# Two AdaLN transformer layers with attention and gated or routed feed-forward

A Trainium2 kernel in raw Bass, and a series of changes to it. Each change is traced through the code, then its result is given.

The kernel runs two transformer layers over 2048 tokens, the first with causal and the second with full attention, and every engine goes through the same Python list `walk` and executes its own items from it. Items of the kinds in `IN_SLOT` alternate between two PSUM bank pairs, 3 and 4 or 5 and 6; `s_fill` and `s_free` count fills and drains for each pair. Attention scores go through banks 0 to 2, `exps` on ScalarE writes them to `probs`, and `values` accumulates four heads in bank 7 at partitions 0, 32, 64 and 96. The row maxima are found ahead of time: `max` blocks are reduced on VectorE, `mp` splits the maximum into two parts, `mt` transposes them, and `place` copies them by DMA into `rows`, so the score matmul subtracts them. Semaphores such as `s_e`, `s_p`, `s_pv`, `s_oc`, `s_mp` and `s_mrow` order these stages.

## The inputs

The reference program's inputs, by name, type and shape:

~~~text
L0_attn_x: float32 [1, 2048, 256]
L0_attn_q_w: float32 [256, 256]
L0_attn_q_b: float32 [256]
L0_attn_k_w: float32 [256, 256]
L0_attn_k_b: float32 [256]
L0_attn_v_w: float32 [256, 256]
L0_attn_v_b: float32 [256]
L0_attn_o_w: float32 [256, 256]
L0_attn_o_b: float32 [256]
L0_ffn_gate_w: float32 [704, 256]
L0_ffn_up_w: float32 [704, 256]
L0_ffn_down_w: float32 [256, 704]
L0_ffn_gate_s: float32 [704]
L0_ffn_up_s: float32 [704]
L0_ffn_down_s: float32 [256]
L0_c: float32 [1, 256]
L0_wmod: float32 [256, 1536]
L1_attn_wq: float32 [256, 256]
L1_attn_bq: float32 [256]
L1_attn_wk: float32 [256, 256]
L1_attn_bk: float32 [256]
L1_attn_wv: float32 [256, 256]
L1_attn_bv: float32 [256]
L1_attn_wo: float32 [256, 256]
L1_attn_bo: float32 [256]
L1_ffn_gate_w: float32 [8, 256]
L1_ffn_shared_wg: float32 [352, 256]
L1_ffn_shared_wu: float32 [352, 256]
L1_ffn_shared_wd: float32 [256, 352]
L1_ffn_exp_wg: float32 [8, 176, 256]
L1_ffn_exp_wu: float32 [8, 176, 256]
L1_ffn_exp_wd: float32 [8, 256, 176]
L1_c: float32 [1, 256]
L1_wmod: float32 [256, 1536]
~~~

## The kernel

This version passes the check below. Parts that the changes do not touch are left out, as marked.

~~~python
from contextlib import ExitStack
import numpy as np
import concourse.bass as bass
from concourse import mybir
F32 = mybir.dt.float32
F16 = mybir.dt.float16
BF16 = mybir.dt.bfloat16
ALU = mybir.AluOpType
ACT = mybir.ActivationFunctionType
AX = mybir.AxisListType
P = 128
T = 2048
D = 256
KD = D // P
NT = T // P
CH = 512
NCH = T // CH
TPC = CH // P
H = 16
HD = D // H
HG = 4
NG = H // HG
HP = HG // 2
NU = NCH * NG
GF = HG * HD
VW = HD + 1
ROW_PARTS = (0, 0, 1)
COL_PARTS = (0, 1, 0)
C0 = 2
M0 = C0 + HD * len(ROW_PARTS)
KM = M0
KS = M0 + 2
BIG = 2048.0
LEAD = 6
SCALES = (HD ** -0.5, D ** -0.5)
EPS = 1e-5
NE = 8
FE = 176
F0 = 704
F1 = NE * FE + 2 * FE
FS = (F0, F1)
NC = tuple(-(-f // P) for f in FS)
RC = NE * FE // P
NLAY = 2
CAUSAL = (True, False)
ROUTE = ((0, 3 * NT // 4), (3 * NT // 4, NT))
def fsize(layer, c):
    return min(P, FS[layer] - P * c)
def steps_of(y, n):
    return TPC * (n // NG + 1) if CAUSAL[y] else NT
def first_step(y, n):
    return sum(steps_of(y, m) for m in range(n))
S0 = [0, first_step(0, NU), first_step(0, NU) + first_step(1, NU)]
def chunks_of(y, n):
    return n // NG + 1 if CAUSAL[y] else NCH
def pairs_of(y, n):
    return [("max", y, n, hp, r, q) for hp in range(HP) for r in range(TPC) for q in range(chunks_of(y, n))]
def placed_at(y, n):
    return max(first_step(y, n) - LEAD, first_step(y, n - 1)) if n else 0
def attention_walk(y, done):
    out = []
    todo = [[b for b in pairs_of(y, n) if b not in done] for n in range(NU)]
    total = first_step(y, NU)
    given = [[] for _ in range(total)]
    ready = {}
    out += todo[0] + [("mp", y, 0)]
    out += todo[1][:4] + [("mt", y, 0), ("place", y, 0)] + todo[1][4:] + [("mp", y, 1)]
    ready[0] = 1
    for n in range(2, NU):
        lo, hi = placed_at(y, n - 1), placed_at(y, n)
        for m, blk in enumerate(todo[n]):
            given[lo + (hi - lo) * m // len(todo[n])].append(blk)
        given[hi - 1].append(("mp", y, n))
        ready[hi] = n
    for n in range(NU):
        steps = steps_of(y, n)
        for k in range(steps):
            s = first_step(y, n) + k
            work = given[s]
            half = (len(work) + 1) // 2
            m, j = (n, k - 1) if k else (n - 1, steps_of(y, n - 1) - 1 if n else 0)
            out.append(("sc", y, s, n, k, 0))
            out += work[:half]
            out.append(("sc", y, s, n, k, 1))
            out += work[half:]
            if s:
                out += [("pv", y, s - 1, m, j, z) for z in range(2)]
            if s and k == 0:
                out.append(("oc", y, n - 1))
            if k == 0 and n and n + 3 < NU:
                out.append(("rows", y, n + 3))
            if s in ready:
                out += [("mt", y, ready[s]), ("place", y, ready[s])]
            if k == 1 and n:
                out.append(("ft", y, n - 1))
            if n and n % NG == 0:
                i = n // NG - 1
                if k == 2:
                    out.append(("bt", y, i))
                if k == 3:
                    out.append(("op", y, i))
                if k == 4:
                    out.append(("st", 2 * y + 1, i))
                if k == 5:
                    out.append(("nm", 2 * y + 1, i))
                if k == 6:
                    out.append(("ln", 2 * y + 1, i))
    out += [("pv", y, total - 1, NU - 1, steps_of(y, NU - 1) - 1, z) for z in range(2)] + [("oc", y, NU - 1)]
    return out
def tail(y, k):
    i = NCH - 1
    return [("ft", y, NU - 1), ("bt", y, i), ("op", y, i), ("st", 2 * y + 1, i), ("nm", 2 * y + 1, i), ("ln", 2 * y + 1, i)][k]
def early_blocks():
    return [[b for n in range(HG) for b in pairs_of(1, n) if b[5] == q] for q in range(NCH)]
def ffn0_walk():
    out = []
    early = early_blocks()
    done = []
    def blocks(q, count):
        for _ in range(count):
            out.append(early[q].pop(0))
            done.append(out[-1])
    def next_rows(tc):
        return [("qk", 1, tc, 0), ("qk", 1, tc, 1), ("keys", 1, tc)]
    for c in range(NC[0]):
        out.extend([("hid", 0, 0, c), tail(0, c)])
    for tc in range(1, NCH):
        p = tc - 1
        after = {0: [("v", 1, p - 1)] if p else [], 1: [("dn", 0, p), ("st", 2, p)], 2: [("nm", 2, p)], 3: [("ln", 2, p)], 4: [], 5: next_rows(p)}
        for c in range(NC[0]):
            out.append(("hid", 0, tc, c))
            out.extend(after[c])
            if (tc, c) == (1, 5):
                out.extend([("rows", 1, n) for n in range(NG)])
            if tc == 2:
                blocks(0, 1 if c >= 1 else 0)
            if tc == 3:
                blocks(0, 2)
    p = NCH - 1
    out.extend([("v", 1, p - 1), ("dn", 0, p), ("st", 2, p)])
    blocks(0, 2)
    out.append(("nm", 2, p))
    blocks(1, 3)
    out.append(("ln", 2, p))
    blocks(1, 3)
    out.extend(next_rows(p))
    blocks(1, 2)
    out.append(("v", 1, p))
    blocks(1, 6)
    return out, done
def ffn1_walk():
    shared, routed = list(range(RC, NC[1])), list(range(RC))
    out = [("lg", 0)]
    for m, (tc, c) in enumerate([(tc, c) for tc in range(2) for c in shared]):
        out.append(("hid", 1, tc, c))
        out.append(tail(1, m))
        if m == 0:
            out.append(("rt", 0))
        if m == 4:
            out += [("rw", tc) for tc in range(NCH - 1)]
    def spread(tc, chunks):
        seq = []
        for c in chunks:
            if c < RC and c % 2 == 0:
                seq.append(("we", tc, c // 2))
            seq.append(("hid", 1, tc, c))
        return seq
    first = spread(0, routed)
# ... lines 169 to 171 left out
    for tc in range(2, NCH):
        seq = spread(tc, shared + routed)
        out += seq[:2] + [("dn", 1, tc - 1)] + seq[2:]
    out.append(("dn", 1, NCH - 1))
    return out
def prologue_walk():
    out = [("cv",), ("st", 0, 0), ("nm", 0, 0), ("st", 0, 1), ("mod", 0), ("ln", 0, 0), ("nm", 0, 1), ("st", 0, 2)]
    out += [("qk", 0, 0, 0), ("qk", 0, 0, 1), ("keys", 0, 0), ("ln", 0, 1), ("gates", 0), ("wo", 0), ("v", 0, 0), ("nm", 0, 2)]
    out += [("st", 0, 3), ("rows", 0, 0), ("rows", 0, 1), ("rows", 0, 2), ("rows", 0, 3)]
    out += [("qk", 0, 1, 0), ("qk", 0, 1, 1), ("keys", 0, 1), ("ln", 0, 2), ("v", 0, 1), ("nm", 0, 3)]
    out += [("mod", 1), ("xb", 0, 0), ("xb", 0, 1), ("xb", 0, 2), ("xb", 0, 3)]
    out += [("qk", 0, 2, 0), ("qk", 0, 2, 1), ("keys", 0, 2), ("ln", 0, 3), ("v", 0, 2), ("gates", 1)]
    out += [("qk", 0, 3, 0), ("qk", 0, 3, 1), ("keys", 0, 3), ("v", 0, 3)]
    return out
def whole_walk():
    middle, done = ffn0_walk()
    return (prologue_walk() + attention_walk(0, []) + [("load", 1)] + [("wd", 0)] + middle + [("wo", 1)]
            + [("xb", 1, tc) for tc in range(NCH)] + attention_walk(1, done) + [("load", 2), ("wd", 1)] + ffn1_walk())
IN_SLOT = ("mod", "ln", "qk", "v", "max", "mt", "ft", "bt", "op", "hid", "dn", "we", "lg", "rw")
def adaln_two_layers(nc, a):
    ctx = ExitStack()
    with ctx:
        def sb(name, shape, dt=F32):
            return ctx.enter_context(nc.sbuf_tensor(name, shape, dt))
        def sem(name):
            return ctx.enter_context(nc.semaphore(name))
        KW = H // 2 * T // 2
        x_sb = sb("x_sb", [P, NT, D])
        key_region = sb("key_region", [P, 2 * KW])
        v_region = sb("v_region", [P, NT * H * VW])
        row_region = sb("row_region", [P, 2 * NG * HP * CH // 2])
        probs = sb("probs", [P, 2, HG, CH])
        hT = sb("hT", [P, KD, T])
        attn_region = sb("attn_region", [P, 2 * KD * CH])
# ... lines 206 to 248 left out
        WM = KD * 6 * D
        wmod = [key_region[:, KW + y * WM:KW + (y + 1) * WM].rearrange("p (k n) -> p k n", k=KD) for y in range(NLAY)]
        stage0 = KW + 2 * NC[0] * CH
        SW = KD * CH
# ... lines 253 to 267 left out
        def take(n):
            ro[0] += n
            return row_region[:, ro[0] - n:ro[0]]
# ... lines 271 to 280 left out
        psum = ctx.enter_context(nc.psum_tensor("psum", [P, 8, CH], F32))
        parts = nc.dram_tensor("parts", (2, 2, D, T), F16, kind="Internal").ap()
# ... lines 283 to 327 left out
        def filled(*item):
            return s_fill[slot[item] % 2], slot[item] // 2 + 1
        def drained(*item):
            return s_free[slot[item] % 2], slot[item] // 2 + 1
        def bank_of(item):
            return 3 + 2 * (slot[item] % 2)
        def bank(b):
            return psum[:, b, :]
        def both(b):
            return psum[:, b:b + 2, :].rearrange("p a n -> p (a n)")
        def rows_loaded(y, n):
            i = n // NG
            return 128 * (i + 1) if y == 0 else 128 * NCH + 128 + 96 * i
        def xh_buf(q, tc):
            return 1 if q % 2 else tc % 2
        def last_hid(tc):
            return [it for it in walk if it[0] == "hid" and it[1] == 0 and it[2] == tc][-1]
        block = ctx.enter_context(nc.Block())
        @block.sync
        def _(sp):
            def load_attn(y):
                for dst, name in ((w_row, "w_row"), (w_col, "w_col"), (w_v, "w_v")):
                    sp.dma_start(dst[:, :, :], a[f"{name}{y}"].rearrange("(k p) n -> p k n", p=P)).then_inc(s_wattn, 16)
                sp.dma_start(w_o[:, :, :], a[f"w_o{y}"].rearrange("(k p) n -> p k n", p=P)).then_inc(s_wattn, 16)
                sp.dma_start(b_row[:, :], a[f"b_row{y}"]).then_inc(s_wattn, 16)
                sp.dma_start(b_col[:, :], a[f"b_col{y}"]).then_inc(s_wattn, 16)
                sp.dma_start(b_v[:, :], a[f"b_v{y}"].partition_broadcast(P)).then_inc(s_wattn, 16)
                sp.dma_start(b_o[:, :], a[f"b_o{y}"].partition_broadcast(P)).then_inc(s_wattn, 16)
            def load_ffn(y):
                for i, name in enumerate(("w_gate", "w_up")):
                    sp.dma_start(up_gate[y][i], a[f"{name}{y}"].rearrange("(k p) n -> p k n", p=P)).then_inc(s_wffn, 16)
            def load_down(y):
                full = FS[y] // P
                sp.dma_start(down[y][:, 0:full, :], a[f"w_down{y}"][0:full * P, :].rearrange("(c p) d -> p c d", p=P)).then_inc(s_wdown, 16)
                sp.dma_start(down[y][0:FS[y] - full * P, full, :], a[f"w_down{y}"][full * P:FS[y], :]).then_inc(s_wdown, 16)
            def store_parts(y, tc, side):
                k = nth["qk", y, tc, side]
                sp.wait_ge(*drained("qk", y, tc, side))
                for f in range(KD):
                    sp.dma_start(parts[side, :, f * P:(f + 1) * P, tc * CH:(tc + 1) * CH].rearrange("k f t -> f k t"),
                                 stage[(k - 1) % 2][:, f, :, :]).then_inc(s_part[(k - 1) % 2], 16)
            def load_rows(y, n):
                i, g = n // NG, n % NG
                if n >= NG:
                    sp.wait_ge(s_e, HG * (S0[y] + first_step(y, n - NG + 1)))
                for par in range(2):
                    if y == 0 or i == 0:
                        sp.dma_start(rows[64 * par:64 * par + C0, g, :, :],
                                     a[f"row_const{y}"][:, :, i * CH:(i + 1) * CH]).then_inc(s_row[g], 16)
                    for k, part in enumerate(ROW_PARTS):
                        src = parts[0, part, g * GF:(g + 1) * GF, i * CH:(i + 1) * CH].rearrange(
                            "(h r c) t -> r c h t", r=2, c=HD)[par]
                        lo = 64 * par + C0 + HD * k
                        sp.dma_start(rows[lo:lo + HD, g, :, :], src).then_inc(s_row[g], 16)
            def load_keys(y, q):
                for b in range(2):
                    sp.wait_ge(s_part[b], 16 * nth["qk", y, q, 1])
                if y and q == 0:
                    sp.wait_ge(s_e, HG * S0[1])
                tok = slice(q * CH, (q + 1) * CH)
                for par in range(2):
                    for k, part in enumerate(COL_PARTS):
                        src = parts[1, part, :, tok].rearrange("(h r c) t -> r c h t", r=2, c=HD)[par]
                        lo = 64 * par + C0 + HD * k
                        sp.dma_start(keys[lo:lo + HD, :, tok], src).then_inc(s_key[q], 16)
            def place_maximum(y, n):
                sp.wait_ge(*drained("mt", y, n))
                for h in range(HG):
                    lo = 64 * (h % 2) + M0
                    sp.dma_start(rows[lo:lo + 2, n % NG, h // 2, :], mrow_t[32 * h:32 * h + 2, :]).then_inc(s_mrow, 16)
            def load_x(tc):
                sp.dma_start(x_sb[:, tc * TPC:(tc + 1) * TPC, :],
                             a["x"][tc * CH:(tc + 1) * CH, :].rearrange("(t p) d -> p t d", p=P)).then_inc(s_x[tc], 16)
            def load_wmod(y):
                sp.dma_start(wmod[y], a[f"wmod{y}"].rearrange("(k p) n -> p k n", p=P)).then_inc(s_wmod[y], 16)
# ... lines 403 to 421 left out
            for it in walk:
# ... lines 423 to 436 left out
                elif it == ("load", 2):
                    sp.wait_ge(s_pv, S0[2])
                    load_down(1)
                elif it[0] == "mp" and it[1:] == (1, 2):
# ... lines 441 to 448 left out
        def _(pool):
            chain = [0]
            def link(ins):
                chain[0] += 1
                ins.then_inc(s_pool, 1)
                pool.wait_ge(s_pool, chain[0])
            def reciprocal_root(q, tc):
                j = nth["st", q, tc] - 1
                pool.wait_ge(s_mv, j + 1)
                if j:
                    pool.wait_ge(s_rstd, j)
                link(nc.gpsimd.tensor_scalar(vare[:, :], mv[:, j % 2, :, 1], EPS, None, ALU.add))
                if j >= 2:
                    pool.wait_ge(s_xh, j - 1)
                nc.gpsimd.tensor_tensor(rstd[:, j % 2, :], vare[:, :], half[:, :], ALU.pow).then_inc(s_rstd, 1)
            def scale_wo(y):
                pool.wait_ge(s_mod, y + 1)
                pool.wait_ge(s_wattn, 128 * (y + 1))
                for g in range(KD):
                    link(nc.gpsimd.tensor_tensor(w_o[:, g, :], w_o[:, g, :], gab[:, y, 0:D], ALU.mult))
                nc.gpsimd.tensor_tensor(b_o[:, :], b_o[:, :], gab[:, y, 0:D], ALU.mult).then_inc(s_wo, 1)
                pool.wait_ge(s_wo, y + 1)
            def add_bias(y, tc):
                pool.wait_ge(s_xh, nth["nm", 2 * y, tc])
                for t in range(TPC * tc, TPC * tc + TPC):
                    ins = nc.gpsimd.tensor_tensor(x_sb[:, t, :], x_sb[:, t, :], b_o[:, :], ALU.add)
                ins.then_inc(s_xb, 1)
            def scale_down(y):
                pool.wait_ge(s_wdown, 32 * (y + 1))
                if y == 0:
                    pool.wait_ge(s_const, 16 * 11)
                    link(nc.gpsimd.tensor_tensor(gab[:, y, D:2 * D], gab[:, y, D:2 * D], down_s[:, :], ALU.mult))
                for c in range(NC[y]):
                    f = fsize(y, c)
                    ins = nc.gpsimd.tensor_tensor(down[y][0:f, c, :], down[y][0:f, c, :], gab[0:f, y, D:2 * D], ALU.mult)
                ins.then_inc(s_wd, 1)
# ... lines 485 to 495 left out
        def _(pe):
            def open_slot(item):
                k = slot[item]
                if k >= 2:
                    pe.wait_ge(s_free[k % 2], k // 2)
                return bank_of(item)
            def modulation(item):
# ... lines 503 to 506 left out
                for i, col in enumerate((2, 5)):
                    for k in range(KD):
                        pe.matmul(bank(b)[:, i * D:(i + 1) * D], csb[:, y * KD + k, :],
                                  wmod[y][:, k, col * D:(col + 1) * D], start=(k == 0), stop=(k == KD - 1))
                for i in range(8):
                    col = (0, 1, 3, 4)[i // 2] * D + (i % 2) * P
                    for k in range(KD):
                        mm = pe.matmul(bank(b + 1)[:, i:i + 1], wmod[y][:, k, col:col + P],
                                       cs[:, y * KD + k:y * KD + k + 1], start=(k == 0), stop=(k == KD - 1))
                mm.then_inc(filled(*item)[0], 1)
            def ln(item):
                q, tc = item[1:]
                b = open_slot(item)
                pe.wait_ge(s_xh, nth["nm", q, tc])
                for c in range(KD):
                    for t in range(TPC):
                        mm = pe.transpose(bank(b + c)[:, t * P:(t + 1) * P], xh[:, xh_buf(q, tc), t, c * P:(c + 1) * P], ident[:, :])
                mm.then_inc(filled(*item)[0], 1)
            def project(item):
                y, tc, side = item[1:]
                b = open_slot(item)
                pe.wait_ge(s_wattn, 128 * (y + 1))
                pe.wait_ge(*drained("ln", 2 * y, tc))
                w = (w_row, w_col)[side]
                for f in range(KD):
                    for k in range(KD):
                        mm = pe.matmul(bank(b + f), w[:, k, f * P:(f + 1) * P], hT[:, k, tc * CH:(tc + 1) * CH],
                                       start=(k == 0), stop=(k == KD - 1))
                mm.then_inc(filled(*item)[0], 1)
            def value(item):
                y, tc = item[1:]
                b = open_slot(item)
                pe.wait_ge(s_wattn, 128 * (y + 1))
                pe.wait_ge(*drained("ln", 2 * y, tc))
                for r in range(TPC):
                    t = TPC * tc + r
                    for k in range(KD):
                        mm = pe.matmul(both(b)[:, r * D:(r + 1) * D], hT[:, k, t * P:(t + 1) * P], w_v[:, k, :],
                                       start=(k == 0), stop=(k == KD - 1))
                mm.then_inc(filled(*item)[0], 1)
            def max_pair(item):
# ... lines 548 to 552 left out
                pe.wait_ge(s_kc, 64)
                last = CAUSAL[y] and q == i
                w = (r + 1) * P if last else CH
                for par in range(2):
                    at = slice(64 * par, 64 * par + KM)
                    mm = pe.matmul(bank(b + par)[:, 0:w], rows[at, g, hp, r * P:(r + 1) * P],
                                   keys[at, g * HP + hp, q * CH:q * CH + w], start=True, stop=not last)
                if last:
                    for z in range(2):
                        for par in range(2):
                            at = slice(64 * par, 64 * par + 64)
                            mm = pe.matmul(bank(b + par)[:, w - P:w], eye2[at, z, :], neg_m[at, z, :], start=False, stop=(z == 1))
                mm.then_inc(filled(*item)[0], 1)
            def max_transpose(item):
                b = open_slot(item)
                pe.wait_ge(s_mp, nth["mp", item[1], item[2]])
                for r in range(TPC):
                    mm = pe.matmul(bank(b)[:, r * P:(r + 1) * P], mp[:, r * HG:(r + 1) * HG, :].rearrange("p h c -> p (h c)"),
                                   identh[:, :], start=True, stop=True)
                mm.then_inc(filled(*item)[0], 1)
            def scores(y, s, n, jt, hp):
                i, g = n // NG, n % NG
                if jt == 0 and hp == 0:
                    pe.wait_ge(s_mrow, 64 * (y * NU + n + 1))
                off = max(0, jt - TPC * i) * P if CAUSAL[y] else 0
                diag = CAUSAL[y] and jt >= TPC * i
                e = HG * (S0[y] + s) + 2 * hp
                for par in range(2):
                    if e + par >= 3:
                        pe.wait_ge(s_p, e + par - 2)
                    at = slice(64 * par, 64 * par + KS)
                    mm = pe.matmul(bank((e + par) % 3)[:, off:CH], keys[at, g * HP + hp, jt * P:(jt + 1) * P],
                                   rows[at, g, hp, off:CH], start=True, stop=not diag)
                    if not diag:
                        mm.then_inc(s_e, 1)
                if diag:
                    for z in range(2):
                        for par in range(2):
                            at = slice(64 * par, 64 * par + 64)
                            mm = pe.matmul(bank((e + par) % 3)[:, off:off + P], eye2[at, z, :], neg_e[at, z, :],
                                           start=False, stop=(z == 1))
                            if z == 1:
                                mm.then_inc(s_e, 1)
            def values(y, s, n, jt, z):
                i, g = n // NG, n % NG
                off = max(0, jt - TPC * i) * P if CAUSAL[y] else 0
                lo, hi = (max(off, z * CH // 2), (z + 1) * CH // 2) if jt else (0, CH * (1 - z))
                if z == 0:
                    pe.wait_ge(s_p, HG * (S0[y] + s + 1))
                if jt == 0 and z == 0:
                    pe.wait_ge(*drained("v", y, (NCH - 1) if not CAUSAL[y] else i))
                    if y * NU + n:
                        pe.wait_ge(s_oc, y * NU + n)
                if lo < hi:
                    for h in range(HG):
                        mm = pe.matmul(psum[32 * h:32 * h + VW, 7, lo:hi], v_sb[:, jt, g * HG + h, :],
                                       probs[:, (S0[y] + s) % 2, h, lo:hi], start=(jt == 0),
                                       stop=(z == 1 and jt == steps_of(y, n) - 1))
                    if z == 1 or jt == 0:
                        mm.then_inc(s_pv, 1)
            def sums_transpose(item):
                b = open_slot(item)
                pe.wait_ge(s_oc, nth["oc", item[1], item[2]])
                for t in range(TPC):
                    mm = pe.transpose(bank(b)[:, t * P:(t + 1) * P], out_sb[:, t * P:(t + 1) * P], ident[:, :])
                mm.then_inc(filled(*item)[0], 1)
            def back_transpose(item):
                y, i = item[1:]
                b = open_slot(item)
                pe.wait_ge(*drained("ft", y, NG * i + NG - 1))
                for f in range(KD):
                    for t in range(TPC):
                        mm = pe.transpose(bank(b + f)[:, t * P:(t + 1) * P], attn_n[:, t, f * P:(f + 1) * P], ident[:, :])
                mm.then_inc(filled(*item)[0], 1)
            def output(item):
                y, i = item[1:]
                b = open_slot(item)
                pe.wait_ge(*drained("bt", y, i))
                pe.wait_ge(s_wo, y + 1)
                for t in range(TPC):
                    for f in range(KD):
                        mm = pe.matmul(both(b)[:, t * D:(t + 1) * D], attn_t[:, f, t * P:(t + 1) * P], w_o[:, f, :],
                                       start=(f == 0), stop=(f == KD - 1))
                mm.then_inc(filled(*item)[0], 1)
            def hidden(item):
                y, tc, c = item[1:]
                b = open_slot(item)
                f = fsize(y, c)
                tok = slice(tc * CH, (tc + 1) * CH)
                pe.wait_ge(s_wffn, 32 * (y + 1))
                pe.wait_ge(*drained("ln", 2 * y + 1, tc))
                for d in range(KD):
                    mm = pe.matmul(psum[0:f, b, :], up_gate[y][0][:, d, c * P:c * P + f], hT[:, d, tok],
                                   start=(d == 0), stop=(d == KD - 1))
                mm.then_inc(s_g, 1)
                for d in range(KD):
                    mm = pe.matmul(psum[0:f, b + 1, :], up_gate[y][1][:, d, c * P:c * P + f], hT[:, d, tok],
                                   start=(d == 0), stop=(d == KD - 1))
                mm.then_inc(filled(*item)[0], 1)
            def spread_weights(item):
                tc, c2 = item[1:]
                b = open_slot(item)
                pe.wait_ge(*drained("rw", tc))
                for c in range(2 * c2, min(2 * c2 + 2, RC)):
                    mm = pe.matmul(bank(b + c % 2), esel[:, c, :], wT[0:3 * NE, tc * CH:(tc + 1) * CH], start=True, stop=True)
                mm.then_inc(filled(*item)[0], 1)
            def down_product(item):
                y, tc = item[1:]
                b = open_slot(item)
                pe.wait_ge(s_wd, y + 1)
                for it in [it for it in walk if it[0:3] == ("hid", y, tc)][-2:]:
                    pe.wait_ge(*drained(*it))
                for r in range(TPC):
                    for c in range(NC[y]):
                        f = fsize(y, c)
                        mm = pe.matmul(both(b)[:, r * D:(r + 1) * D], hid[y][tc % 2][0:f, c, r * P:(r + 1) * P],
                                       down[y][0:f, c, :], start=(c == 0), stop=(c == NC[y] - 1))
                mm.then_inc(filled(*item)[0], 1)
            def logits(item):
                lo, hi = ROUTE[item[1]]
                b = open_slot(item)
                pe.wait_ge(*drained("ln", 3, hi // TPC - 1))
                for t in range(lo, hi):
                    for k in range(KD):
                        mm = pe.matmul(bank(b)[:, t * NE:(t + 1) * NE], hT[:, k, t * P:(t + 1) * P], gate_w[:, k, :],
                                       start=(k == 0), stop=(k == KD - 1))
                mm.then_inc(filled(*item)[0], 1)
            def router_transpose(item):
                tc = item[1]
                b = open_slot(item)
                pe.wait_ge(s_rp, 2 if tc == NCH - 1 else 1)
                for r in range(TPC):
                    mm = pe.matmul(psum[0:3 * NE, b, r * P:(r + 1) * P],
                                   r_p[:, tc * TPC + r, :, :].rearrange("p k e -> p (k e)"), identb[:, :], start=True, stop=True)
                mm.then_inc(filled(*item)[0], 1)
            pe.wait_ge(s_ident, 16)
            for it in walk:
# ... lines 690 to 695 left out
                elif it[0] == "v":
                    value(it)
                elif it[0] == "max":
                    if it[1:3] == (0, 0) and it[3:] == (0, 0, 0):
                        pe.wait_ge(s_const, 16 * 11)
                    max_pair(it)
                elif it[0] == "mt":
                    max_transpose(it)
                elif it[0] == "sc":
                    scores(*it[1:])
                elif it[0] == "pv":
                    values(*it[1:])
                elif it[0] == "ft":
# ... lines 709 to 724 left out
        def _(act):
# ... lines 726 to 742 left out
            def high_parts(item):
                y, tc, side = item[1:]
                k = nth[item]
                act.wait_ge(*filled(*item))
                if k > 2:
                    act.wait_ge(s_part[(k - 1) % 2], 32 * ((k - 1) // 2))
                for f in range(KD):
                    nc.scalar.activation(stage[(k - 1) % 2][:, f, 0, :], bank(bank_of(item) + f), ACT.Identity,
                                         bias=(b_row, b_col)[side][:, f:f + 1]).then_inc(s_h, 1)
            def exps(y, s, n, jt, hp):
                i = n // NG
                off = max(0, jt - TPC * i) * P if CAUSAL[y] else 0
                if s == 0 and y == 0 and hp == 0:
                    act.wait_ge(s_mod, NLAY)
                if S0[y] + s >= 2 and hp == 0:
                    act.wait_ge(s_pv, S0[y] + s - 1)
                for par in range(2):
                    e = HG * (S0[y] + s) + 2 * hp + par
                    act.wait_ge(s_e, e + 1)
                    nc.scalar.activation(probs[:, (S0[y] + s) % 2, 2 * hp + par, off:CH], psum[:, e % 3, off:CH],
                                         ACT.Exp, scale=SCALES[y]).then_inc(s_p, 1)
            def copy_maximum(item):
                act.wait_ge(*filled(*item))
                if nth[item] > 1:
                    act.wait_ge(s_mrow, 64 * (nth[item] - 1))
                nc.scalar.activation(mrow_t[:, :], bank(bank_of(item)), ACT.Identity).then_inc(drained(*item)[0], 1)
            def copy_out(item):
                y, n = item[1:]
                act.wait_ge(s_pv, S0[y] + first_step(y, n + 1))
                if nth[item] > 1:
                    u = nth[item] - 2
                    act.wait_ge(*filled("ft", u // NU, u % NU))
                nc.scalar.activation(out_sb[:, :], bank(7), ACT.Identity).then_inc(s_oc, 1)
            def copy_features(item):
                y, i = item[1:]
                act.wait_ge(*filled(*item))
                if i:
                    act.wait_ge(*filled("ln", 2 * y + 1, i - 1))
                elif y:
                    act.wait_ge(*filled("ln", 2, NCH - 1))
                else:
                    act.wait_ge(*filled("ln", 0, NCH - 1))
                nc.scalar.activation(attn_t[:, :, :].rearrange("p k t -> p (k t)"), both(bank_of(item)), ACT.Identity).then_inc(
                    drained(*item)[0], 1)
            def silu(item):
# ... lines 788 to 790 left out
                if k > 2:
                    before = [it for it in walk if it[0] == "hid"][k - 3]
                    if before[1] == 1 and before[3] < RC:
                        act.wait_ge(s_ut, [it for it in walk if it[0] == "hid" and it[1] == 1 and it[3] < RC].index(before) + 1)
                    else:
                        act.wait_ge(*drained(*before))
                nc.scalar.activation(sil[k % 2][0:f, :], psum[0:f, bank_of(item), :], ACT.Silu,
                                     scale=gate_s[0:f, c:c + 1] if y == 0 else 1.0).then_inc(s_sil, 1)
            def copy_weights(item):
                k = nth[item]
                act.wait_ge(*filled(*item))
                if k > 2:
                    tc, c2 = [it for it in walk if it[0] == "we"][k - 3][1:]
                    act.wait_ge(*drained("hid", 1, tc, min(2 * c2 + 1, RC - 1)))
                n = min(2, RC - 2 * item[2])
                nc.scalar.activation(wx[k % 2][:, 0:n, :], psum[:, bank_of(item):bank_of(item) + n, :], ACT.Identity).then_inc(
                    drained(*item)[0], 1)
            def router_exp(item):
                lo, hi = ROUTE[item[1]]
                act.wait_ge(*filled(*item))
                nc.scalar.activation(r_s[:, lo:hi, :], bank(bank_of(item))[:, lo * NE:hi * NE].rearrange("p (t e) -> p t e", e=NE),
                                     ACT.Exp, scale=-1.0).then_inc(drained(*item)[0], 1)
            for it in walk:
                if it[0] == "ln":
                    ln(it)
                elif it[0] == "qk":
                    high_parts(it)
                elif it[0] == "sc":
                    exps(*it[1:])
                elif it[0] == "mt":
                    copy_maximum(it)
                elif it[0] == "oc":
                    copy_out(it)
                elif it[0] == "bt":
                    copy_features(it)
                elif it[0] == "hid":
                    silu(it)
                elif it[0] == "we":
                    copy_weights(it)
                elif it[0] == "lg":
                    router_exp(it)
        @block.vector
        def _(dve):
            chain = [0]
            def link(ins):
                chain[0] += 1
                ins.then_inc(s_dve, 1)
                dve.wait_ge(s_dve, chain[0])
            V = nc.vector
            def silu_of_c():
                link(V.memset(mp[:, :, :], 0.0))
                link(V.memset(v_sb[:, :, :, HD], 1.0))
                link(V.memset(bank(7), 0.0))
                dve.wait_ge(s_ce, 1)
                link(V.tensor_scalar(ce[:, :], ce[:, :], 1.0, None, ALU.add))
                link(V.reciprocal(ce[:, :], ce[:, :]))
                link(V.tensor_tensor(cs[:, :], ce[:, :], c_sb[:, :], ALU.mult))
                for k in range(2 * KD):
                    ins = V.tensor_copy(csb[:, k, :], cs[:, k:k + 1].to_broadcast([P, P]))
                ins.then_inc(s_cs, 1)
            def shifts(item):
                y, b = item[1], bank_of(item)
                dve.wait_ge(*filled(*item))
                link(V.tensor_copy(gab[:, y, :], bank(b)))
                V.tensor_copy(modc[:, y, :], bank(b + 1)[:, 0:8]).then_inc(drained(*item)[0], 1)
                dve.wait_ge(*drained(*item))
                for i in (2, 6):
                    ins = V.tensor_scalar(modc[:, y, i:i + 2], modc[:, y, i:i + 2], 1.0, None, ALU.add)
                ins.then_inc(s_modc, 1)
            def gates(y):
                g = gab[:, y, :]
                link(V.tensor_scalar(gtmp[:, 0, :], g, 0.0, 2.0, ALU.is_ge, ALU.mult))
                link(V.scalar_tensor_tensor(gtmp[:, 1, :], g, -1.0, g, ALU.mult, ALU.max))
                link(V.tensor_scalar(gtmp[:, 1, :], gtmp[:, 1, :], 0.25, None, ALU.max))
                V.scalar_tensor_tensor(g, gtmp[:, 0, :], -1.0, gtmp[:, 1, :], ALU.add, ALU.mult).then_inc(s_mod, 1)
            def stats_of(q, tc):
                j = nth["st", q, tc] - 1
                if q == 0:
                    dve.wait_ge(s_x[tc], 16)
                elif q % 2 == 1:
                    dve.wait_ge(*drained("op", q // 2, tc))
                else:
                    dve.wait_ge(*drained("dn", 0, tc))
                for t in range(TPC):
                    ins = V.bn_stats(stats[:, t, :], x_sb[:, tc * TPC + t, :])
                link(ins)
                if j >= 2:
                    dve.wait_ge(s_xh, j - 1)
                    dve.wait_ge(s_rstd, j - 1)
                for t in range(TPC):
                    ins = V.bn_aggr(mv[:, j % 2, t, :], stats[:, t, :])
                ins.then_inc(s_mv, 1)
# ... lines 883 to 896 left out
            def low_parts(item):
                y, tc, side = item[1:]
                k = nth[item]
                for f in range(KD):
                    dve.wait_ge(s_h, KD * (k - 1) + f + 1)
                    ins = V.scalar_tensor_tensor(stage[(k - 1) % 2][:, f, 1, :], bank(bank_of(item) + f),
                                                 (b_row, b_col)[side][:, f:f + 1], stage[(k - 1) % 2][:, f, 0, :],
                                                 ALU.add, ALU.subtract)
                ins.then_inc(drained(*item)[0], 1)
            def value(item):
                y, tc = item[1:]
                dve.wait_ge(*filled(*item))
                V.tensor_tensor(v_sb[:, TPC * tc:TPC * tc + TPC, :, 0:HD],
                                both(bank_of(item)).rearrange("p (t h c) -> p t h c", t=TPC, h=H),
                                b_v[:, :].rearrange("p (h c) -> p h c", h=H).unsqueeze(1).to_broadcast([P, TPC, H, HD]),
                                ALU.add).then_inc(drained(*item)[0], 1)
            def normalise(item):
                y, n = item[1:]
                g, b = n % NG, bank_of(item)
                if g == 0 and n:
                    dve.wait_ge(*filled("bt", y, n // NG - 1))
                elif g == 0:
                    dve.wait_ge(*filled("ln", 2 * y, NCH - 2))
                dve.wait_ge(*filled(*item))
                sums = bank(b).rearrange("p (t h c) -> p t h c", t=TPC, h=HG)
                link(V.reciprocal(rden[:, :, :], sums[:, :, :, HD]))
                V.tensor_tensor(attn_n[:, :, g * GF:(g + 1) * GF].rearrange("p t (h c) -> p t h c", h=HG),
                                sums[:, :, :, 0:HD], rden[:, :, :].unsqueeze(3).to_broadcast([P, TPC, HG, HD]),
                                ALU.mult).then_inc(drained(*item)[0], 1)
                dve.wait_ge(*drained(*item))
            def add_to_x(item):
                y, i = item[1:]
                if item[0] == "op":
                    dve.wait_ge(s_xb, nth["xb", y, i])
                dve.wait_ge(*filled(*item))
                tiles = x_sb[:, TPC * i:TPC * i + TPC, :].rearrange("p t d -> p (t d)")
                V.tensor_tensor(tiles, both(bank_of(item)), tiles, ALU.add).then_inc(drained(*item)[0], 1)
            def reduce_pair(item):
                y, n, hp, r, q = item[1:]
                last = CAUSAL[y] and q == n // NG
                w = (r + 1) * P if last else CH
                b = bank_of(item)
                dve.wait_ge(*filled(*item))
                at = r * HG + 2 * hp
                V.tensor_reduce(mpart[:, n % NG, at:at + 2, q:q + 1], psum[:, b:b + 2, 0:w], AX.X, ALU.max).then_inc(
                    drained(*item)[0], 1)
            def max_parts(item):
                y, n = item[1:]
                mine = [it for it in walk if it[0:3] == ("max", y, n)]
                for it in mine[-2:]:
                    dve.wait_ge(*drained(*it))
                link(V.tensor_reduce(mx[:, :], mpart[:, n % NG, :, 0:chunks_of(y, n)], AX.X, ALU.max))
                u = y * NU + n
                if u:
                    dve.wait_ge(*filled("mt", (u - 1) // NU, (u - 1) % NU))
                link(V.tensor_scalar(mp[:, :, 0], mx[:, :], -1.0 / BIG, None, ALU.mult))
                V.scalar_tensor_tensor(mp[:, :, 1], mp[:, :, 0], -BIG, mx[:, :], ALU.mult, ALU.subtract).then_inc(s_mp, 1)
            def hidden(item):
                y, tc, c = item[1:]
# ... lines 956 to 999 left out
            def router_rows(item):
                tc = item[1]
                dve.wait_ge(*filled(*item))
                V.tensor_copy(wT[0:3 * NE, tc * CH:(tc + 1) * CH], psum[0:3 * NE, bank_of(item), :]).then_inc(drained(*item)[0], 1)
            for it in walk:
                if it[0] == "cv":
# ... lines 1006 to 1044 left out
    def halves(m):
        m = m.reshape(2, P // 2, P).transpose(1, 0, 2)
        return np.concatenate([m, m]).astype(bf)
# ... lines 1048 to 1059 left out
    def columns(b):
        n = -(-b.shape[0] // P)
        out = np.zeros((n * P,), b.dtype)
        out[:b.shape[0]] = b
        return np.ascontiguousarray(out.reshape(n, P).T)
# ... lines 1065 to 1081 left out
def kernel(**inputs):
    import concourse.bacc as bacc
    from concourse.bass_utils import run_bass_kernel_spmd
    arrays = laid_out(inputs)
    nc = bacc.Bacc("TRN2", target_bir_lowering=False, num_devices=1)
    aps = {k: nc.dram_tensor(f"in_{k}", x.shape, mybir.dt.from_np(x.dtype), kind="ExternalInput").ap()
           for k, x in arrays.items()}
    aps["out"] = nc.dram_tensor("out", (T, D), F32, kind="ExternalOutput").ap()
    adaln_two_layers(nc, aps)
    got = run_bass_kernel_spmd(nc, [{f"in_{k}": x for k, x in arrays.items()}], core_ids=[0])
    return got.results[0]["out"].reshape(1, T, D)
~~~

## The check

Each version is built for the chip and then run in the instruction-level simulator with its race detector on. The run must end, and the outputs must be finite and agree with the reference within bounds. A version can fail by a data race (a PSUM bank conflict among them), a semaphore race, a deadlock, NaN or inf, wrong values, a read of memory that it has not written, or a refusal by the build. The simulator fills memory that was never written with NaN and refuses most reads of bytes that still belong to an earlier tile.

## Change 1, to the kernel above

~~~diff
--- before.py
+++ after.py
@@ -31,7 +31,6 @@
 KM = M0
 KS = M0 + 2
 BIG = 2048.0
-LEAD = 6
 SCALES = (HD ** -0.5, D ** -0.5)
 EPS = 1e-5
 NE = 8
@@ -55,42 +54,39 @@
     return n // NG + 1 if CAUSAL[y] else NCH
 def pairs_of(y, n):
     return [("max", y, n, hp, r, q) for hp in range(HP) for r in range(TPC) for q in range(chunks_of(y, n))]
-def placed_at(y, n):
-    return max(first_step(y, n) - LEAD, first_step(y, n - 1)) if n else 0
 def attention_walk(y, done):
     out = []
     todo = [[b for b in pairs_of(y, n) if b not in done] for n in range(NU)]
     total = first_step(y, NU)
+    out += todo[0] + [("mp", y, 0)]
+    ahead = todo[1][:4]
+    todo[1] = todo[1][4:]
+    out += ahead + [("mt", y, 0), ("place", y, 0)]
     given = [[] for _ in range(total)]
-    ready = {}
-    out += todo[0] + [("mp", y, 0)]
-    out += todo[1][:4] + [("mt", y, 0), ("place", y, 0)] + todo[1][4:] + [("mp", y, 1)]
-    ready[0] = 1
-    for n in range(2, NU):
-        lo, hi = placed_at(y, n - 1), placed_at(y, n)
+    for n in range(1, NU):
+        a = max(0, first_step(y, n - 1) - 3)
+        b = first_step(y, n) - 3
         for m, blk in enumerate(todo[n]):
-            given[lo + (hi - lo) * m // len(todo[n])].append(blk)
-        given[hi - 1].append(("mp", y, n))
-        ready[hi] = n
+            given[a + (b - a) * m // len(todo[n])].append(blk)
+        given[b - 1].append(("mp", y, n))
     for n in range(NU):
         steps = steps_of(y, n)
         for k in range(steps):
             s = first_step(y, n) + k
             work = given[s]
             half = (len(work) + 1) // 2
-            m, j = (n, k - 1) if k else (n - 1, steps_of(y, n - 1) - 1 if n else 0)
             out.append(("sc", y, s, n, k, 0))
             out += work[:half]
             out.append(("sc", y, s, n, k, 1))
             out += work[half:]
             if s:
-                out += [("pv", y, s - 1, m, j, z) for z in range(2)]
-            if s and k == 0:
-                out.append(("oc", y, n - 1))
-            if k == 0 and n and n + 3 < NU:
-                out.append(("rows", y, n + 3))
-            if s in ready:
-                out += [("mt", y, ready[s]), ("place", y, ready[s])]
+                m, j = (n, k - 1) if k else (n - 1, steps_of(y, n - 1) - 1)
+                out.append(("pv", y, s - 1, m, j))
+                if k == 0:
+                    out.append(("oc", y, n - 1))
+            if k == 0 and n + 3 < NU:
+                if n:
+                    out.append(("rows", y, n + 3))
             if k == 1 and n:
                 out.append(("ft", y, n - 1))
             if n and n % NG == 0:
@@ -105,7 +101,9 @@
                     out.append(("nm", 2 * y + 1, i))
                 if k == 6:
                     out.append(("ln", 2 * y + 1, i))
-    out += [("pv", y, total - 1, NU - 1, steps_of(y, NU - 1) - 1, z) for z in range(2)] + [("oc", y, NU - 1)]
+            if n + 1 < NU and k == steps - 2:
+                out += [("mt", y, n + 1), ("place", y, n + 1)]
+    out += [("pv", y, total - 1, NU - 1, steps_of(y, NU - 1) - 1), ("oc", y, NU - 1)]
     return out
 def tail(y, k):
     i = NCH - 1
@@ -593,23 +591,18 @@
                                            start=False, stop=(z == 1))
                             if z == 1:
                                 mm.then_inc(s_e, 1)
-            def values(y, s, n, jt, z):
+            def values(y, s, n, jt):
                 i, g = n // NG, n % NG
-                off = max(0, jt - TPC * i) * P if CAUSAL[y] else 0
-                lo, hi = (max(off, z * CH // 2), (z + 1) * CH // 2) if jt else (0, CH * (1 - z))
-                if z == 0:
-                    pe.wait_ge(s_p, HG * (S0[y] + s + 1))
-                if jt == 0 and z == 0:
+                pe.wait_ge(s_p, HG * (S0[y] + s + 1))
+                if jt == 0:
                     pe.wait_ge(*drained("v", y, (NCH - 1) if not CAUSAL[y] else i))
                     if y * NU + n:
                         pe.wait_ge(s_oc, y * NU + n)
-                if lo < hi:
-                    for h in range(HG):
-                        mm = pe.matmul(psum[32 * h:32 * h + VW, 7, lo:hi], v_sb[:, jt, g * HG + h, :],
-                                       probs[:, (S0[y] + s) % 2, h, lo:hi], start=(jt == 0),
-                                       stop=(z == 1 and jt == steps_of(y, n) - 1))
-                    if z == 1 or jt == 0:
-                        mm.then_inc(s_pv, 1)
+                off = max(0, jt - TPC * i) * P if CAUSAL[y] else 0
+                for h in range(HG):
+                    mm = pe.matmul(psum[32 * h:32 * h + VW, 7, off:CH], v_sb[:, jt, g * HG + h, :],
+                                   probs[:, (S0[y] + s) % 2, h, off:CH], start=(jt == 0), stop=(jt == steps_of(y, n) - 1))
+                mm.then_inc(s_pv, 1)
             def sums_transpose(item):
                 b = open_slot(item)
                 pe.wait_ge(s_oc, nth["oc", item[1], item[2]])
@@ -840,7 +833,6 @@
             def silu_of_c():
                 link(V.memset(mp[:, :, :], 0.0))
                 link(V.memset(v_sb[:, :, :, HD], 1.0))
-                link(V.memset(bank(7), 0.0))
                 dve.wait_ge(s_ce, 1)
                 link(V.tensor_scalar(ce[:, :], ce[:, :], 1.0, None, ALU.add))
                 link(V.reciprocal(ce[:, :], ce[:, :]))
~~~

The change merges the two half-width `values` calls into one, moves `mt` and `place` to the second-last step of each unit, respreads the `max` blocks, and drops the `memset` of `bank(7)`. Two things are to be checked: whether every element of `bank(7)` that `copy_out` reads into `out_sb` has been written, and whether `mp`, `mt` and `place` for each unit precede the `scores` that wait on `s_mrow`.

The four matmuls of `values` write `psum[32 * h:32 * h + VW, 7, off:CH]`. With `VW` = 17 they cover partitions 0–16, 32–48, 64–80 and 96–112, which is 68 of 128. The Trainium skill's PSUM page states that a matmul leaves the data of a written quadrant's inactive partitions untouched. The slots use banks 3 to 6 and `scores` uses banks 0 to 2, so the dropped `link(V.memset(bank(7), 0.0))` was the only printed writer of the other 60 partitions. `copy_out` reads `bank(7)` whole, 128 partitions by 512 columns, into `out_sb`. The first `oc`, at step 4, therefore reads rows 17–31 and their counterparts in three quadrants unwritten. On a chip they hold what earlier work left, and `sums_transpose` takes them in.

For unit n of 1 or more, `given[b - 1]` puts `mp` at `first_step(y, n)` - 4. `mt` and `place` come at `k == steps - 2` of the unit before, which is `first_step(y, n)` - 2. The waiting `scores` start at `first_step(y, n)`. Unit 0's three items precede the loop, so this place holds and the unwritten read decides.

Verdict: it reads memory that it has not written, or goes out of bounds.

Result: the version read memory that it had not written, or went out of bounds.

~~~text
RuntimeError: Attempt to read data for psum tensor psum (id: 1) accessed memory that's partially uninitialized
~~~

## Change 2, to the kernel above

~~~diff
--- before.py
+++ after.py
@@ -31,7 +31,6 @@
 KM = M0
 KS = M0 + 2
 BIG = 2048.0
-LEAD = 6
 SCALES = (HD ** -0.5, D ** -0.5)
 EPS = 1e-5
 NE = 8
@@ -55,42 +54,39 @@
     return n // NG + 1 if CAUSAL[y] else NCH
 def pairs_of(y, n):
     return [("max", y, n, hp, r, q) for hp in range(HP) for r in range(TPC) for q in range(chunks_of(y, n))]
-def placed_at(y, n):
-    return max(first_step(y, n) - LEAD, first_step(y, n - 1)) if n else 0
 def attention_walk(y, done):
     out = []
     todo = [[b for b in pairs_of(y, n) if b not in done] for n in range(NU)]
     total = first_step(y, NU)
+    out += todo[0] + [("mp", y, 0)]
+    ahead = todo[1][:4]
+    todo[1] = todo[1][4:]
+    out += ahead + [("mt", y, 0), ("place", y, 0)]
     given = [[] for _ in range(total)]
-    ready = {}
-    out += todo[0] + [("mp", y, 0)]
-    out += todo[1][:4] + [("mt", y, 0), ("place", y, 0)] + todo[1][4:] + [("mp", y, 1)]
-    ready[0] = 1
-    for n in range(2, NU):
-        lo, hi = placed_at(y, n - 1), placed_at(y, n)
+    for n in range(1, NU):
+        a = max(0, first_step(y, n - 1) - 3)
+        b = first_step(y, n) - 3
         for m, blk in enumerate(todo[n]):
-            given[lo + (hi - lo) * m // len(todo[n])].append(blk)
-        given[hi - 1].append(("mp", y, n))
-        ready[hi] = n
+            given[a + (b - a) * m // len(todo[n])].append(blk)
+        given[b - 1].append(("mp", y, n))
     for n in range(NU):
         steps = steps_of(y, n)
         for k in range(steps):
             s = first_step(y, n) + k
             work = given[s]
             half = (len(work) + 1) // 2
-            m, j = (n, k - 1) if k else (n - 1, steps_of(y, n - 1) - 1 if n else 0)
             out.append(("sc", y, s, n, k, 0))
             out += work[:half]
             out.append(("sc", y, s, n, k, 1))
+            if s:
+                m, j = (n, k - 1) if k else (n - 1, steps_of(y, n - 1) - 1)
+                out.append(("pv", y, s - 1, m, j))
+                if k == 0:
+                    out.append(("oc", y, n - 1))
             out += work[half:]
-            if s:
-                out += [("pv", y, s - 1, m, j, z) for z in range(2)]
-            if s and k == 0:
-                out.append(("oc", y, n - 1))
-            if k == 0 and n and n + 3 < NU:
-                out.append(("rows", y, n + 3))
-            if s in ready:
-                out += [("mt", y, ready[s]), ("place", y, ready[s])]
+            if k == 0 and n + 3 < NU:
+                if n:
+                    out.append(("rows", y, n + 3))
             if k == 1 and n:
                 out.append(("ft", y, n - 1))
             if n and n % NG == 0:
@@ -105,7 +101,9 @@
                     out.append(("nm", 2 * y + 1, i))
                 if k == 6:
                     out.append(("ln", 2 * y + 1, i))
-    out += [("pv", y, total - 1, NU - 1, steps_of(y, NU - 1) - 1, z) for z in range(2)] + [("oc", y, NU - 1)]
+            if n + 1 < NU and k == steps - 2:
+                out += [("mt", y, n + 1), ("place", y, n + 1)]
+    out += [("pv", y, total - 1, NU - 1, steps_of(y, NU - 1) - 1), ("oc", y, NU - 1)]
     return out
 def tail(y, k):
     i = NCH - 1
@@ -593,23 +591,18 @@
                                            start=False, stop=(z == 1))
                             if z == 1:
                                 mm.then_inc(s_e, 1)
-            def values(y, s, n, jt, z):
+            def values(y, s, n, jt):
                 i, g = n // NG, n % NG
-                off = max(0, jt - TPC * i) * P if CAUSAL[y] else 0
-                lo, hi = (max(off, z * CH // 2), (z + 1) * CH // 2) if jt else (0, CH * (1 - z))
-                if z == 0:
-                    pe.wait_ge(s_p, HG * (S0[y] + s + 1))
-                if jt == 0 and z == 0:
+                pe.wait_ge(s_p, HG * (S0[y] + s + 1))
+                if jt == 0:
                     pe.wait_ge(*drained("v", y, (NCH - 1) if not CAUSAL[y] else i))
                     if y * NU + n:
                         pe.wait_ge(s_oc, y * NU + n)
-                if lo < hi:
-                    for h in range(HG):
-                        mm = pe.matmul(psum[32 * h:32 * h + VW, 7, lo:hi], v_sb[:, jt, g * HG + h, :],
-                                       probs[:, (S0[y] + s) % 2, h, lo:hi], start=(jt == 0),
-                                       stop=(z == 1 and jt == steps_of(y, n) - 1))
-                    if z == 1 or jt == 0:
-                        mm.then_inc(s_pv, 1)
+                off = max(0, jt - TPC * i) * P if CAUSAL[y] else 0
+                for h in range(HG):
+                    mm = pe.matmul(psum[32 * h:32 * h + VW, 7, off:CH], v_sb[:, jt, g * HG + h, :],
+                                   probs[:, (S0[y] + s) % 2, h, off:CH], start=(jt == 0), stop=(jt == steps_of(y, n) - 1))
+                mm.then_inc(s_pv, 1)
             def sums_transpose(item):
                 b = open_slot(item)
                 pe.wait_ge(s_oc, nth["oc", item[1], item[2]])
~~~

The change merges the two half-width `values` calls into one, issues `pv` and `oc` before the second half of `work`, and moves `mt` and `place` to each unit's second-last step. Two things are to be checked: whether the waits on `s_p`, `s_pv` and `s_oc` can all be met in the new order, and whether each unit's `mp` precedes its `mt` and follows the previous unit's.

In layer 0, the second `sc` of step s waits for `s_p` of 4s and 4s + 1. The `exps` behind the latter waits for `s_pv` of s - 1, and PE issued those products by step s - 1. `pv` of step s - 1 waits for `s_p` of 4s, whose scores are also earlier. The old pair raised `s_pv` once per step, and the merged call does too: 160 + 256 = 416 = `S0[2]`. At `k == 0`, `copy_out` needs the `pv` just ahead of it; the next unit's `jt == 0` product comes at `k == 1`, after that `oc`. Each wait thus points to an earlier item, in layer 1 with `S0[1]` added to the steps and `NU` to the units.

Unit n's window starts at `first_step(y, n - 1) - 3`, where unit n - 1's window ended, or at 0 for unit 1. Its `mp` falls at `first_step(y, n)` - 4 and its `mt` two steps later. Every unit has at least 4 steps, so `mt` of unit n - 1, at `first_step(y, n - 1)` - 2 or before the loop, precedes `mp` of unit n. The wait in `max_parts` for that fill is met, and both orders hold.

Verdict: it passes the check.

Result: the version passed the check.

## Change 3, on top of change 2

~~~diff
--- before.py
+++ after.py
@@ -78,6 +78,7 @@
             out.append(("sc", y, s, n, k, 0))
             out += work[:half]
             out.append(("sc", y, s, n, k, 1))
+            out += work[half:]
             if s:
                 m, j = (n, k - 1) if k else (n - 1, steps_of(y, n - 1) - 1)
                 out.append(("pv", y, s - 1, m, j))
~~~

The change adds a line that appends `work[half:]` before the `pv` items, while the existing line that appends it after `oc` stays. Two things are to be checked: whether each `max` and `mp` item occurs in `walk` as often as `slot` and `nth` assume, and whether the waits from `filled`, `drained` and `s_mp` match the increments that the engines issue.

At layer 0's step 0, `given[0]` holds unit 1's last four blocks and `("mp", 0, 1)`: 5 items, so `half` is 3. `work[half:]` is `("max", 0, 1, 1, 3, 0)` and that `mp`. With s = 0 nothing stands between the two appends, so this pair of items occurs twice in a row. `slot[item]` is looked up by the item, so both copies of the block have one number k and one bank pair.

On PE, copy 2 waits for the same `s_free` count as copy 1, already reached, so no reduction holds it back. On DVE, `reduce_pair` for copy 2 waits for the same `filled` count, k // 2 + 1, which copy 1 already passed. Its `tensor_reduce` is thus ordered only after copy 1's fill. Copy 2's own `max_pair` matmuls into that pair, including the `eye2` and `neg_m` ones, are unordered with this read, and so is the pair's next fill, whose `s_free` wait does not need copy 2's drain. The Trainium skill's PSUM page requires a semaphore between two engines on one bank and quadrant, so this is a race.

`max_parts` also raises `s_mp` twice for one `nth`, but its reader, unit 1's `mt`, comes only at step 2.

Verdict: it fails with a data race.

Result: the version failed with a data race.

~~~text
PsumBankConflict: PSUM bank conflict (core 0): DVE READ(psum) and the earlier PE WRITE(psum) both use PSUM bank 5, partitions 0-31, and nothing orders them: the earlier instruction is PE instruction #265 and engine DVE is only synchronized with PE instructions through #248. Two engines may not access one 2048-byte PSUM bank within the same 32-partition quadrant at the same time, reads included and whether or not their bytes overlap (here partitions 0-127 on PE and 0-127 on DVE): the bank is one single-ported RAM per partition and the hardware does not arbitrate. On trn2 the NEFF runs to completion and NRT reports TRAINIUM_NC_ERROR_TYPE_PSUM_COLLISION (NRT_EXEC_COMPLETED_WITH_ERR, code 1004), a colliding read can return corrupted data and a colliding Activation or DVE write is mostly dropped; measured for every pairing of a PE write, an Activation read or write and a DVE read or write in one block, clean across quadrants and across banks. Order the two with a semaphore wait, or put them on different banks. (neuron-cc's scheduler fences such pairs, in a pass concourse does not run; Tile serializes the accesses to each PSUM bank.)
[cut]
~~~
